# Extra bf16 matmuls added to the tensor engine's stream during the first hop's slots

A Trainium2 kernel in raw Bass, reviewed for correctness before it was run.

## The reference

~~~python
import numpy as np
import jax
import jax.numpy as jnp
def _softmax(x, axis=-1):
    return jax.nn.softmax(x, axis=axis)
def _gelu(x):
    return jax.nn.gelu(x, approximate=True)
def _silu(x):
    return jax.nn.silu(x)
def _sigmoid(x):
    return jax.nn.sigmoid(x)
def _layernorm(x, axis=-1, eps=1e-05):
    m = jnp.mean(x, axis=axis, keepdims=True)
    v = jnp.var(x, axis=axis, keepdims=True)
    return (x - m) / jnp.sqrt(v + eps)
def _scatter_add(tgt, idx, src, axis=0):
    return tgt.at[idx].add(src)
def _segment_sum(src, seg, n):
    return jax.ops.segment_sum(src, seg, n)
kernel_name = 'mk_gnn_preln_d2_gnn_r8_1a0f18'
def setup_inputs(seed: int=0):
    np.random.seed(seed)
    _w = jnp.asarray
    def _rec_inputs():
        import jax
        import jax.numpy as jnp
        _gk = jax.random.key(seed)
        x = -0.0008691 + 1 * jax.random.normal(jax.random.fold_in(_gk, 1), (12500, 128), jnp.float32)
        _s = jax.random.randint(jax.random.fold_in(_gk, 2), (100000,), 0, 12500, jnp.int32)
        _d = jax.random.randint(jax.random.fold_in(_gk, 3), (100000,), 0, 12500, jnp.int32)
        _loop = jnp.arange(12500, dtype=jnp.int32)
        src = jnp.concatenate([_s, _d, _loop])
        dst = jnp.concatenate([_d, _s, _loop])
        _o = jnp.argsort(dst, stable=True)
        src = src[_o]
        dst = dst[_o]
        edge_type_2 = jax.random.randint(jax.random.fold_in(_gk, 12), (212500,), 0, 2, jnp.int32)
        return (x, src, dst, edge_type_2)
    x, src, dst, edge_type_2 = _rec_inputs()
    def _L0_gnn_setup():
        import jax, jax.numpy as jnp
        import numpy as np
        IN_DIM = 128
        OUT_DIM = 128
        N_NODES = 1250
        N_EDGES = 80000
        key = jax.random.key(seed)
        ks = jax.random.split(key, 9)
        X = jax.random.normal(ks[0], (N_NODES, IN_DIM), dtype=jnp.float32)
        edge_index = jax.random.randint(ks[1], (2, N_EDGES), 0, N_NODES, dtype=jnp.int64)
        edge_types = jax.random.randint(ks[2], (N_EDGES,), 0, 2, dtype=jnp.int64)
        s = 1.0 / np.sqrt(IN_DIM)
        W_data = jax.random.uniform(ks[3], (OUT_DIM, IN_DIM), minval=-s, maxval=s, dtype=jnp.float32)
        b_data = jax.random.uniform(ks[4], (OUT_DIM,), minval=-s, maxval=s, dtype=jnp.float32)
        W_control = jax.random.uniform(ks[5], (OUT_DIM, IN_DIM), minval=-s, maxval=s, dtype=jnp.float32)
        b_control = jax.random.uniform(ks[6], (OUT_DIM,), minval=-s, maxval=s, dtype=jnp.float32)
        W_self = jax.random.uniform(ks[7], (OUT_DIM, IN_DIM), minval=-s, maxval=s, dtype=jnp.float32)
        b_self = jax.random.uniform(ks[8], (OUT_DIM,), minval=-s, maxval=s, dtype=jnp.float32)
        return {'X': X, 'edge_index': edge_index, 'edge_types': edge_types, 'W_data': W_data, 'b_data': b_data, 'W_control': W_control, 'b_control': b_control, 'W_self': W_self, 'b_self': b_self}
    _L0_gnn_all = _L0_gnn_setup()
    _L0_gnn_in = {k: v for k, v in _L0_gnn_all.items() if k in ('W_data', 'b_data', 'W_control', 'b_control', 'W_self', 'b_self')}
    del _L0_gnn_all
    def _L1_gnn_setup():
        import jax, jax.numpy as jnp
        import numpy as np
        N = 6250
        E = 80000
        D = 128
        NUM_LAYERS = 2
        key = jax.random.key(seed)
        k1, k2 = jax.random.split(key)
        emb = jax.random.normal(k1, (N, D), dtype=jnp.float32)
        edge_index = jax.random.randint(k2, (2, E), 0, N, dtype=jnp.int64)
        return {'emb': emb, 'edge_index': edge_index}
    _L1_gnn_all = _L1_gnn_setup()
    _L1_gnn_in = {k: v for k, v in _L1_gnn_all.items() if k in ()}
    del _L1_gnn_all
    return {'x': x, 'src': src, 'dst': dst, 'edge_type_2': edge_type_2, 'L0_gnn_W_data': _L0_gnn_in['W_data'], 'L0_gnn_b_data': _L0_gnn_in['b_data'], 'L0_gnn_W_control': _L0_gnn_in['W_control'], 'L0_gnn_b_control': _L0_gnn_in['b_control'], 'L0_gnn_W_self': _L0_gnn_in['W_self'], 'L0_gnn_b_self': _L0_gnn_in['b_self']}
def reference(x, src, dst, edge_type_2, L0_gnn_W_data, L0_gnn_b_data, L0_gnn_W_control, L0_gnn_b_control, L0_gnn_W_self, L0_gnn_b_self):
    import jax
    import jax.numpy as jnp
    def _L0_gnn_ref(X, edge_index, edge_types, W_data, b_data, W_control, b_control, W_self, b_self):
        import jax, jax.numpy as jnp
        import numpy as np
        IN_DIM = 128
        OUT_DIM = 128
        N_NODES = 1250
        N_EDGES = 80000
        src, dst = (edge_index[0], edge_index[1])
        Xs = X[src]
        m_data = Xs @ W_data.T + b_data
        m_ctrl = Xs @ W_control.T + b_control
        msg = jnp.where((edge_types == 0)[:, None], m_data, m_ctrl)
        agg = jax.ops.segment_sum(msg, dst, num_segments=X.shape[0])
        out = agg + (X @ W_self.T + b_self)
        return jax.nn.relu(out)
    def _L1_gnn_ref(emb, edge_index):
        import jax, jax.numpy as jnp
        import numpy as np
        N = 6250
        E = 80000
        D = 128
        NUM_LAYERS = 2
        row, col = (edge_index[0], edge_index[1])
        n = emb.shape[0]
        ones = jnp.ones(row.shape[0], dtype=emb.dtype)
        deg = jax.ops.segment_sum(ones, col, num_segments=n)
        deg_inv_sqrt = jnp.where(deg > 0, jax.lax.rsqrt(deg), 0.0).astype(emb.dtype)
        norm = deg_inv_sqrt[row] * deg_inv_sqrt[col]
        x = emb
        out = x
        for _ in range(NUM_LAYERS):
            msgs = x[row] * norm[:, None]
            x = jax.ops.segment_sum(msgs, col, num_segments=n)
            out = out + x
        return out / (NUM_LAYERS + 1)
    edge_index = jnp.stack([src, dst])
    h = jnp.maximum(_layernorm(x, axis=-1), 0.0)
    x = x + _L0_gnn_ref(h, edge_index, edge_type_2, L0_gnn_W_data, L0_gnn_b_data, L0_gnn_W_control, L0_gnn_b_control, L0_gnn_W_self, L0_gnn_b_self)
    h = jnp.maximum(_layernorm(x, axis=-1), 0.0)
    x = x + _L1_gnn_ref(h, edge_index)
    return x
_drawn_inputs = setup_inputs
def setup_inputs(seed=0):
    import zlib
    import numpy as np
    out = dict(_drawn_inputs(seed))
    spreads = {}
    factors = {'L0_gnn_b_self': 3.353}
    for name, (base, spread) in spreads.items():
        noise = np.random.default_rng([zlib.crc32(name.encode()), seed]).standard_normal(out[name].shape)
        drawn = base * np.exp(spread * noise) if base else spread * noise
        out[name] = jnp.asarray(drawn.astype(out[name].dtype))
    for name, factor in factors.items():
        out[name] = (out[name] * factor).astype(out[name].dtype)
    return out
~~~

## The kernel before

This version passed the check below.

Parts that the change does not touch are left out, as marked.

~~~python
from contextlib import ExitStack
import concourse.bass as bass
from concourse import mybir
P = 128
CHUNKS = 8
GROUP = CHUNKS * P
RING = 4
EARLY = 4
WINDOW = 80
NODE_BLOCKS = 4
BATCH = NODE_BLOCKS * P
PAIR = 2
PAIR_NODES = PAIR * P
MESSAGES = 4
KINDS = 3
LOADS = 5
EDGE_STEP = 24
TILES_AT_ONCE = 4
CELL = 4
CELLS = P // CELL
QUAD = 4
QUADS = CELLS // QUAD
CELL_BANKS = 3
DENSE_BATCHES = 12
DENSE_TILES = DENSE_BATCHES * NODE_BLOCKS
PAIR_TILES = 8
SPLITS = 3
HALVES = 2
PIECES = 7
STEP_BLOCKS = 7
DENSE_SLOTS = 101
CELL_START = 24
CELL_END = 206
XIN = 3
MARGIN = 48
KEPT = 816
FAR = 1 << 20
EPS = 1e-5
HOPS = 2
F32 = mybir.dt.float32
BF16 = mybir.dt.bfloat16
I32 = mybir.dt.int32
ALU = mybir.AluOpType
ACT = mybir.ActivationFunctionType
AX_X = mybir.AxisListType.X
ds = bass.ds
class Steps:
    def __init__(self, engine, semaphore):
        self.engine, self.semaphore, self.done = engine, semaphore, 0
    def then_wait(self, instruction):
        instruction.then_inc(self.semaphore, 1)
        self.done += 1
        self.engine.wait_ge(self.semaphore, self.done)
def gnn_kernel(nc, x, src, dst, edge_type, w_data, b_data, w_control, b_control, w_self, b_self, out):
    n_nodes, features = x.shape
    n_edges = src.shape[0]
    assert features == P
    real_blocks = -(-n_nodes // P)
    whole = n_nodes // P
    tail = n_nodes - whole * P
    total = -(-real_blocks // NODE_BLOCKS)
    padded = total * BATCH
    pairs = real_blocks // PAIR
    load = -(-real_blocks // LOADS)
    assert real_blocks % PAIR == 0 and tail and real_blocks % (PIECES * STEP_BLOCKS) == 0
    tiles = -(-n_edges // (P * P))
    chunks = tiles * P
    groups = chunks // CHUNKS
    last_edge = (tiles - 1) * P * P
    full_rows = (n_edges - last_edge) // P
    odd_edges = n_edges - last_edge - full_rows * P
    last_size = -(-n_edges // P) - (groups - 1) * CHUNKS
    pair_chunks = PAIR_TILES * P
    assert 1 <= last_size <= CHUNKS and tiles > PAIR_TILES and n_nodes < 1 << 14
    def expected(group):
        return group * GROUP * n_nodes / n_edges
    def closed_before(group):
        return max(0, int((expected(group) - MARGIN) // BATCH))
    dense_nodes = DENSE_TILES * P
    first_group = next(g for g in range(groups) if expected(g + 1) + MARGIN >= dense_nodes)
    hop_groups = groups - first_group
    skipped = closed_before(first_group)
    assert skipped == DENSE_BATCHES - 1
    group_of_close = [next((g for g in range(groups - 1) if closed_before(g + 1) > s), groups - 1) for s in range(total)]
    assert (group_of_close[DENSE_BATCHES - 1] + 1) * GROUP + P <= pair_chunks * P
    first_of = [0, groups, groups + hop_groups]
    places = [(0, g) for g in range(groups)] + [(k, g) for k in (1, 2) for g in range(first_group, groups)]
    n_places = len(places)
    def size_of(group):
        return last_size if group == groups - 1 else CHUNKS
    landed_by = []
    for o, (_, group) in enumerate(places):
        landed_by.append((landed_by[o - RING] if o >= RING else 0) + 16 * size_of(group))
    cuts = [[(group_of_close[s], s) for s in range(total)]]
    cuts += [[(max(0, group_of_close[s] - first_group), s) for s in range(skipped, total)] for _ in range(HOPS)]
    first_cut = [0, len(cuts[0]), len(cuts[0]) + len(cuts[1])]
    steps_per_tile = real_blocks // STEP_BLOCKS
    steps_per_hop = DENSE_TILES * steps_per_tile
    step_end = [min(steps_per_hop, -(-(i + 1) * steps_per_hop // DENSE_SLOTS)) for i in range(hop_groups)]
    def slot_of_step(step):
        return next(i for i in range(hop_groups) if step_end[i] > step)
    tile_slot = [slot_of_step((t + 1) * steps_per_tile - 1) for t in range(DENSE_TILES)]
    def spread_out(wanted):
        placed = []
        for slot, s in sorted(wanted):
            placed.append((max(slot, placed[-1][0] + 2 if placed else 0), s))
        return placed
    hop_wanted = [(tile_slot[(s + 1) * NODE_BLOCKS - 1], s) for s in range(DENSE_BATCHES)]
    hop_wanted += [(slot, s) for slot, s in cuts[1] if s >= DENSE_BATCHES]
    events = [spread_out(cuts[0]), spread_out(hop_wanted), spread_out(hop_wanted)]
    event_of = [{s: k * total + i for i, (_, s) in enumerate(events[k])} for k in range(HOPS + 1)]
    def is_dense(k, s):
        return k > 0 and s < DENSE_BATCHES
    turns = [(k, s) for k in range(HOPS + 1) for _, s in events[k] if not is_dense(k, s)]
    turn_of = {place: r for r, place in enumerate(turns)}
    def cut_before(k, i):
        return first_cut[k] + sum(slot < i for slot, _ in cuts[k])
    lowest = [closed_before(g) * BATCH for g in range(groups)]
    highest = []
    for g in range(groups):
        top = cut_before(0, g) * BATCH + KEPT - WINDOW
        if g >= first_group:
            top = min(top, (skipped + cut_before(1, g - first_group) - first_cut[1]) * BATCH + KEPT - WINDOW)
        if g == first_group:
            top = min(top, dense_nodes - 1)
        assert expected(g) + MARGIN <= top
        highest.append(top)
    quads = DENSE_TILES * QUADS
    cell_slots = CELL_END - CELL_START
    def quads_before(i):
        return min(quads, max(0, i - CELL_START) * quads // cell_slots)
    def quads_of_slot(i):
        return range(quads_before(i), quads_before(i + 1))
    def slot_of_quad(quad):
        return next(i for i in range(groups) if quads_before(i + 1) > quad)
    typed_table = nc.dram_tensor("typed_table", (2 * real_blocks * P, P), F32, kind="Internal").ap()
    tables = [typed_table] + [nc.dram_tensor(f"hop_table{n}", (padded, P), F32, kind="Internal").ap() for n in range(HOPS)]
    parts = [nc.dram_tensor(f"parts{n}", (total * NODE_BLOCKS, P, SPLITS * P), BF16, kind="Internal").ap() for n in range(HOPS)]
    own_rows = nc.dram_tensor("own_rows", (real_blocks * P, P), F32, kind="Internal").ap()
    resid = nc.dram_tensor("resid", (padded, P), F32, kind="Internal").ap()
    strips = nc.dram_tensor("strips", (DENSE_TILES, P, real_blocks, P), BF16, kind="Internal").ap()
    edge_pairs = nc.dram_tensor("edge_pairs", (pair_chunks * P, 2), F32, kind="Internal").ap()
    base_dram = nc.dram_tensor("base_dram", (1, groups), I32, kind="Internal").ap()
    ends_dram = nc.dram_tensor("ends_dram", (2, chunks), F32, kind="Internal").ap()
    with ExitStack() as ctx:
        def sbuf(name, shape, dtype=F32):
            return ctx.enter_context(nc.sbuf_tensor(name, [P, *shape], dtype))
        def semaphore(name):
            return ctx.enter_context(nc.semaphore(name))
        def semaphores(name, n):
            return [semaphore(f"{name}{i}") for i in range(n)]
# ... lines 152 to 198 left out
        one_short = sbuf("one_short", [2], BF16)
        identity = sbuf("identity", [P])
        before_cell = sbuf("before_cell", [NODE_BLOCKS, P])
        all_twos = sbuf("all_twos", [P])
        cell_line = sbuf("cell_line", [P])
# ... lines 204 to 235 left out
        def bank(name, n):
            return ctx.enter_context(nc.psum_tensor(name, [P, n, 512], F32))
# ... lines 238 to 242 left out
        edge_bank = sums_bank[:, 1, :]
        small = wide[:, CELL_BANKS, :]
        weights_in = semaphore("weights_in")
        x_in = semaphores("x_in", LOADS)
        src_in = semaphore("src_in")
        type_in = semaphore("type_in")
        dst_in = semaphore("dst_in")
        padded_x = semaphore("padded_x")
        padded_edges = semaphore("padded_edges")
        filled = semaphore("filled")
        limits_made = semaphore("limits_made")
        iota_made = semaphore("iota_made")
        identity_made = semaphore("identity_made")
        lines_made = semaphore("lines_made")
        count_made = semaphore("count_made")
        weights_turned = semaphore("weights_turned")
        weights_copied = semaphore("weights_copied")
        x_measured = semaphore("x_measured")
        variance_ready = semaphore("variance_ready")
        spread_ready = semaphore("spread_ready")
        norm_ready = semaphore("norm_ready")
        step = semaphore("step")
        pool_step = semaphore("pool_step")
        h_ready = semaphore("h_ready")
        h_turned = semaphore("h_turned")
        h_copied = semaphore("h_copied")
        typed_summed = semaphore("typed_summed")
        message_ready = semaphore("message_ready")
        message_stored = semaphores("message_stored", MESSAGES)
        sources_ready = semaphore("sources_ready")
        dst_ready = semaphore("dst_ready")
        min_ready = semaphore("min_ready")
        min_turned = semaphore("min_turned")
        base_made = semaphore("base_made")
        base_stored = semaphore("base_stored")
        base_in = semaphore("base_in")
        edges_turned = semaphore("edges_turned")
        edges_copied = semaphore("edges_copied")
        pairs_made = semaphore("pairs_made")
        pairs_stored = semaphore("pairs_stored")
        worst_ready = semaphore("worst_ready")
        worst_turned = semaphore("worst_turned")
        prepared = semaphore("prepared")
        rows_landed = semaphores("rows_landed", RING)
        hot_ready = semaphore("hot_ready")
        summed = semaphore("summed")
        added = semaphore("added")
        cut_made = semaphore("cut_made")
        index_halved = semaphore("index_halved")
        edges_counted = semaphore("edges_counted")
        cells_placed = semaphore("cells_placed")
        numbers_before_ready = semaphore("numbers_before_ready")
        cells_in = semaphores("cells_in", 2)
        cells_turned = semaphore("cells_turned")
        cells_ready = semaphore("cells_ready")
        strip_hot_ready = semaphore("strip_hot_ready")
        strip_made = semaphore("strip_made")
        strip_kept = semaphore("strip_kept")
        strips_stored = semaphores("strips_stored", 2)
        table_in = semaphores("table_in", PIECES)
        table_used = semaphore("table_used")
        strip_in = semaphores("strip_in", 2 * HALVES)
        strip_used = semaphore("strip_used")
        tile_made = semaphore("tile_made")
        tile_read = semaphore("tile_read")
        xin_in = semaphores("xin_in", XIN)
        own_rows_in = semaphores("own_rows_in", 2)
        stage_turned = semaphore("stage_turned")
        degree_turned = semaphore("degree_turned")
        degree_read = semaphore("degree_read")
        fresh_made = semaphore("fresh_made")
        batch_variance = semaphore("batch_variance")
        batch_root = semaphore("batch_root")
        batch_norm = semaphore("batch_norm")
        batch_step = semaphore("batch_step")
        fresh_ready = semaphore("fresh_ready")
        scaled_ready = semaphore("scaled_ready")
        high_ready = semaphore("high_ready")
        left_ready = semaphore("left_ready")
        middle_ready = semaphore("middle_ready")
        split_ready = semaphore("split_ready")
        resid_ready = semaphore("resid_ready")
# ... lines 325 to 328 left out
        rest_index = semaphore("rest_index")
        rest_landed = semaphores("rest_landed", HOPS + 1)
        rest_hot = semaphore("rest_hot")
        rest_summed = semaphore("rest_summed")
        rest_added = semaphore("rest_added")
        rest_step = semaphore("rest_step")
        rest_done = semaphore("rest_done")
        rest_cleared = semaphore("rest_cleared")
# ... lines 337 to 368 left out
        TURN, PLACE, FETCH, CELLS_TURN = 2, 4, 10, 12
# ... lines 370 to 376 left out
        LAST = 5
# ... lines 378 to 544 left out
        def _(pool):
            pool.memset(one[:, :], 1.0).then_inc(filled, 1)
            pool.memset(one_short[:, :], 1.0).then_inc(filled, 1)
            pool.memset(identity[:, :], 0.0).then_inc(filled, 1)
            pool.iota(iota, pattern=[[1, 512]], base=0, channel_multiplier=0).then_inc(iota_made, 1)
            pool.wait_ge(filled, 3)
            pool.affine_select(out=identity[:, :], in_=identity[:, :], compare_op=ALU.not_equal, fill=1.0,
                               base=0, pattern=[[-1, P]], channel_multiplier=1).then_inc(identity_made, 1)
            pool.memset(all_twos[:, :], 2.0).then_inc(lines_made, 1)
            pool.memset(numbers_before[:, :], 0.0).then_inc(lines_made, 1)
            pool.memset(before_cell[:, :, :], 2.0).then_inc(lines_made, 1)
            pool.wait_ge(lines_made, 3)
            pool.affine_select(out=before_cell[:, :, :], in_=before_cell[:, :, :], compare_op=ALU.is_gt, fill=0.0,
                               base=0, pattern=[[-P, NODE_BLOCKS], [CELL, P]], channel_multiplier=-1).then_inc(lines_made, 1)
            pool.memset(xin[:, :, :], 0.0).then_inc(filled, 1)
# ... lines 560 to 709 left out
        def _(pe):
            pe.wait_ge(identity_made, 1)
            pe.wait_ge(weights_in, 16 * 2 * KINDS)
            for n in range(KINDS):
                last = pe.transpose(turned[:, n * P:(n + 1) * P], weights[:, n * P:(n + 1) * P], identity[:, :])
            last.then_inc(weights_turned, 1)
            def turn_h(i):
# ... lines 717 to 719 left out
                for b in range(PAIR):
                    last = pe.transpose(pair_turned[i % 2][:, b * P:(b + 1) * P], normed[i % 2][:, b * P:(b + 1) * P], identity[:, :])
                last.then_inc(h_turned, 1)
            def type_h(i):
                pe.wait_ge(h_copied, i + 1)
                if i >= 2:
                    pe.wait_ge(message_ready, i - 1)
                for b in range(PAIR):
                    last = pe.matmul(wide[:, i % 2 * PAIR + b, 0:KINDS * P], normed_t[i % 2][:, b * P:(b + 1) * P],
                                     w_all[:, :], start=True, stop=True)
                last.then_inc(typed_summed, 1)
            def turn_edges(n):
                if n == 0:
                    pe.wait_ge(sources_ready, 1)
                    pe.wait_ge(base_made, 2)
                else:
                    pe.wait_ge(edges_copied, n)
                for t in tiles_of_round(n):
                    raw = type_f if n < rounds else dst_f
                    last = pe.transpose(edge_bank[:, t % TILES_AT_ONCE * P:(t % TILES_AT_ONCE + 1) * P], raw[:, t * P:(t + 1) * P], identity[:, :])
                last.then_inc(edges_turned, 1)
            pe.wait_ge(weights_copied, 1)
            turn_h(0)
            for i in range(pairs):
                if i + 1 < pairs:
                    turn_h(i + 1)
                type_h(i)
                if i == EDGE_STEP + 1:
                    pe.wait_ge(min_ready, 1)
                    pe.transpose(edge_bank[0:tiles, 0:P], chunk_min[:, :], identity[:, :])
                    pe.transpose(edge_bank[0:tiles, P:2 * P], dst_f.rearrange("p (k e) -> p k e", k=tiles)[:, :, P - 1], identity[:, :]
                                 ).then_inc(min_turned, 1)
                if edge_round(i) is not None:
                    turn_edges(edge_round(i))
            pe.wait_ge(worst_ready, 1)
            for n in range(KINDS):
                last = pe.transpose(edge_bank[0:1, n * P:(n + 1) * P], worst[:, n:n + 1], identity[:, :])
            last.then_inc(worst_turned, 1)
            def sum_rows(bank, slot, size, hots, columns):
                for c in range(size):
                    last = pe.matmul(sums_bank[:, bank, 0:columns], rows[:, slot, c, :], hots[:, c, :],
                                     start=(c == 0), stop=(c == size - 1))
                return last
            def count_edges(bank, size, hots, columns):
                for c in range(size):
                    upper = hots[:, c, :].bitcast(BF16).rearrange("p (w t) -> p w t", t=2)[:, :, 1]
                    last = pe.matmul(sums_bank[0:1, bank, P:P + columns], one_short[:, 0:1], upper,
                                     start=(c == 0), stop=(c == size - 1))
                return last
            def wait_small(reads):
                for semaphore_of, count in zip((degree_read, numbers_before_ready, cells_ready), reads):
                    if count:
                        pe.wait_ge(semaphore_of, count)
            def turn_degrees(s, row, reads):
                wait_small(reads)
                for b in range(held(s)):
                    last = pe.matmul(small[:, b:b + 1], row[0:1, b * P:(b + 1) * P], one[0:1, 0:1], start=True, stop=True)
                last.then_inc(degree_turned, 1)
            def turn_sums(r, s, columns, read):
                if r:
                    pe.wait_ge(fresh_made, read)
                for b in range(held(s)):
                    last = pe.transpose(turned[:, b * P:(b + 1) * P], columns[:, b * P:(b + 1) * P], identity[:, :])
                last.then_inc(stage_turned, 1)
            pe.wait_ge(prepared, 1)
            flag = pe.value_load(uneven[0:1, 0:1], min_val=0, max_val=1)
            with pe.If(flag > 0):
                for k in range(HOPS + 1):
                    with pe.Fori(0, groups) as g:
                        landed = g * (16 * CHUNKS) + 16 * CHUNKS
                        pe.compute_val(landed)
                        pe.wait_ge(prepared, 1)
                        pe.wait_ge(rest_landed[k], landed)
                        with pe.Fori(0, real_blocks) as w:
                            pe.wait_ge(rest_hot, g * real_blocks + w + (k * groups * real_blocks + 1))
                            last = sum_rows(0, 0, CHUNKS, wide_hot, P)
                            if k == 0:
                                last = count_edges(0, CHUNKS, wide_hot, P)
                            last.then_inc(rest_summed, 1)
                    pe.wait_ge(rest_done, (k + 1) * groups + 1)
                    for s in range(total):
                        if k == 0:
                            turn_degrees(s, all_degrees[:, s * BATCH:(s + 1) * BATCH], (s, 0, 0))
                        n = k * total + s
                        turn_sums(n, s, all_sums[:, s * BATCH:(s + 1) * BATCH], n)
                pe.nop()
            with pe.Else():
                def sum_group(o):
                    k, group = places[o]
                    slot = o % RING
                    pe.wait_ge(hot_ready, o + 1)
                    if o >= 2:
                        pe.wait_ge(added, o - 1)
                    pe.wait_ge(rows_landed[slot], landed_by[o])
                    last = sum_rows(o % 2, slot, size_of(group), hot[:, slot, :, :], WINDOW)
                    if k == 0:
                        last = count_edges(o % 2, size_of(group), hot[:, slot, :, :], WINDOW)
                    last.then_inc(summed, 1)
                def make_cells(quad):
                    pe.wait_ge(strip_hot_ready, quad + 1)
                    for w in range(QUAD):
                        nth = quad * QUAD + w
                        if nth >= CELL_BANKS:
                            pe.wait_ge(strip_kept, nth - CELL_BANKS + 1)
                        pe.matmul(wide[:, nth % CELL_BANKS, 0:real_blocks * CELL], quad_low[quad % 2][:, w, :], quad_hot[quad % 2][:, w, :],
                                  start=True, stop=True).then_inc(strip_made, 1)
                def place_cells(s, reads):
                    wait_small(reads)
                    pe.wait_ge(degree_read, s + 1)
                    for b in range(NODE_BLOCKS):
                        pe.matmul(small[:, 16:17], before_cell[:, b, :], batch_degree[:, b:b + 1], start=(b == 0), stop=(b == NODE_BLOCKS - 1))
                    for b in range(NODE_BLOCKS):
                        last = pe.matmul(small[:, 17:18], all_twos[:, :], batch_degree[:, b:b + 1], start=(b == 0), stop=(b == NODE_BLOCKS - 1))
                    last.then_inc(edges_counted, 1)
                def turn_cells(s, reads):
                    wait_small(reads)
                    pe.wait_ge(cells_in[s % 2], 16 * (s // 2 + 1))
                    for n in range(2):
                        last = pe.transpose(small[:, (2 + n) * P:(3 + n) * P], cell_rows[s % 2][:, :, n], identity[:, :])
                    last.then_inc(cells_turned, 1)
                def dense_step(k, step_of_hop):
                    tile, within = divmod(step_of_hop, steps_per_tile)
                    nth = (k - 1) * DENSE_TILES + tile
                    half, within_half = divmod(within, steps_per_tile // HALVES)
                    piece, within_piece = divmod(within, steps_per_tile // PIECES)
                    place = (nth * HALVES + half) % (2 * HALVES)
                    if within == 0:
                        if nth >= 4:
                            pe.wait_ge(tile_read, nth - 3)
                        elif nth == 0:
                            pe.wait_ge(strip_kept, DENSE_TILES * CELLS)
                            pe.wait_ge(degree_read, total)
                    if within_half == 0:
                        pe.wait_ge(strip_in[place], 16 * ((nth * HALVES + half) // (2 * HALVES) + 1))
                    if tile == 0 and within_piece == 0:
                        pe.wait_ge(table_in[piece], 16 * k)
                    for b in range(within * STEP_BLOCKS, (within + 1) * STEP_BLOCKS):
                        last = pe.matmul(wide[:, nth % 4, 0:SPLITS * P], strip_ring[tile % 2][:, b, :], table_parts[:, b, :],
                                         start=(b == 0), stop=(b == real_blocks - 1))
                        if tile == DENSE_TILES - 1 and (b + 1) % (real_blocks // PIECES) == 0 and b < real_blocks - 1:
                            last.then_inc(table_used, 1)
                    if within == steps_per_tile - 1:
                        last.then_inc(tile_made, 1)
                    elif (within + 1) % (steps_per_tile // HALVES) == 0:
                        last.then_inc(strip_used, 1)
                for k in range(HOPS + 1):
                    for i in range(slots_of(k) + LAST):
                        if i < slots_of(k):
                            sum_group(first_of[k] + i)
                        if k == 0 and i < groups:
                            for quad in quads_of_slot(i):
                                make_cells(quad)
                        elif k and i < hop_groups:
                            for j in steps_of_slot(i):
                                dense_step(k, j)
                        turning = event_at(k, i - 2)
                        if turning and not is_dense(k, turning[1]):
                            n, s = turning
                            r = turn_of[k, s]
                            j = next(first_cut[k] + j for j, (_, cut) in enumerate(cuts[k]) if cut == s)
                            pe.wait_ge(cut_made, j + 1)
                            if k == 0:
                                turn_degrees(s, degrees[j % 2], small_reads(i, TURN))
                            before = event_of[turns[r - 1][0]][turns[r - 1][1]] + 1 if r else 0
                            turn_sums(r, s, sums[:, j % 2, :], before)
                        placing, fetched = event_at(k, i - PLACE), event_at(k, i - CELLS_TURN)
                        if k == 0 and placing and placing[1] < DENSE_BATCHES:
                            place_cells(placing[1], small_reads(i, PLACE))
                        if k == 0 and fetched and fetched[1] < DENSE_BATCHES:
                            turn_cells(fetched[1], small_reads(i, CELLS_TURN))
                pe.nop()
        @block.vector
        def _(dve):
            chain = Steps(dve, step)
            done = chain.then_wait
            dve.memset(x_all[:, whole * P:real_blocks * P], 0.0).then_inc(padded_x, 1)
            for raw, value in ((raw_src, 0), (raw_type, 0), (raw_dst, FAR)):
                dve.memset(raw[:, (tiles - 1) * P:tiles * P], value).then_inc(padded_edges, 1)
            dve.wait_ge(iota_made, 1)
            dve.tensor_copy(count_up, iota).then_inc(count_made, 1)
            dve.tensor_scalar(cell_line[:, :], iota[:, 0:P], P, None, ALU.mult).then_inc(count_made, 1)
            def measure(statistics, values, n):
                for b in range(n):
                    last = dve.bn_stats(statistics[:, b, :], values[:, b * P:(b + 1) * P])
                return last
            for n in range(LOADS):
                dve.wait_ge(x_in[n], 16 * (1 + (n == LOADS - 1)))
                first, end = n * load, min((n + 1) * load, real_blocks)
                measure(bn[:, first:end, :], x_all[:, first * P:end * P], end - first).then_inc(x_measured, 1)
            dve.wait_ge(weights_turned, 1)
            dve.tensor_copy(w_all[:, :], turned[:, 0:KINDS * P]).then_inc(weights_copied, 1)
            dve.wait_ge(x_measured, LOADS)
            def variances(statistics, mean, difference, square, into, ready, wait):
                dve.tensor_tensor(mean, statistics[:, :, 1], statistics[:, :, 4], ALU.add)
                dve.tensor_tensor(square, statistics[:, :, 2], statistics[:, :, 5], ALU.add)
                wait(dve.tensor_tensor(difference, statistics[:, :, 1], statistics[:, :, 4], ALU.subtract))
                wait(dve.scalar_tensor_tensor(out=difference, in0=difference, scalar=0.25, in1=difference,
                                              op0=ALU.mult, op1=ALU.mult))
                wait(dve.scalar_tensor_tensor(out=square, in0=square, scalar=1.0 / P, in1=difference,
                                              op0=ALU.mult, op1=ALU.add))
                dve.tensor_scalar(into, square, EPS, None, ALU.add).then_inc(ready, 1)
            variances(bn, means, skew, squares, spread, variance_ready, done)
            dve.wait_ge(spread_ready, 1)
            done(dve.reciprocal(rstd, spread))
            dve.scalar_tensor_tensor(out=shift, in0=means, scalar=-0.5, in1=rstd, op0=ALU.mult, op1=ALU.mult).then_inc(norm_ready, 1)
            biases = b_all[:, :].unsqueeze(1).to_broadcast([P, PAIR, KINDS * P])
            def add_biases(i):
                if i >= MESSAGES:
                    dve.wait_ge(message_stored[i % MESSAGES], 32 * (i // MESSAGES))
                dve.wait_ge(typed_summed, i + 1)
                dve.tensor_tensor(messages[i % MESSAGES], wide[:, i % 2 * PAIR:(i % 2 + 1) * PAIR, 0:KINDS * P], biases, ALU.add
                                  ).then_inc(message_ready, 1)
            def find_bases():
                dve.wait_ge(min_turned, 1)
                by_chunk = edge_bank[0:tiles, 0:P]
                done(dve.tensor_reduce(group_min[0:tiles, :], by_chunk.rearrange("k (g c) -> k g c", c=CHUNKS), AX_X, ALU.min))
                dve.tensor_scalar(group_base[0:tiles, :], group_min[0:tiles, :], float(n_nodes - 1), 0.0, ALU.min, ALU.max
                                  ).then_inc(base_made, 1)
                dve.tensor_copy(chunk_ends[0:tiles, :, :], edge_bank[0:tiles, 0:2 * P].rearrange("k (a c) -> k a c", a=2)
                                ).then_inc(base_made, 1)
            for i in range(pairs):
                add_biases(i)
                if i == EDGE_STEP:
                    dve.wait_ge(dst_ready, 1)
                    dve.tensor_reduce(chunk_min[:, :], dst_f.rearrange("p (k e) -> p k e", k=tiles), AX_X, ALU.min
                                      ).then_inc(min_ready, 1)
                if i == EDGE_STEP + 1:
                    find_bases()
                n = edge_round(i)
                if n is not None:
                    columns = slice(tiles_of_round(n)[0] * P, (tiles_of_round(n)[-1] + 1) * P)
                    dve.wait_ge(edges_turned, n + 1)
                    dve.tensor_copy((index if n < rounds else local)[:, columns], edge_bank[:, 0:columns.stop - columns.start]
                                    ).then_inc(edges_copied, 1)
            dve.wait_ge(edges_copied, 2 * rounds)
            dve.tensor_copy(scratch[0], local[:, 0:pair_chunks]).then_inc(step, 1)
            dve.wait_ge(base_in, 64)
            by_group = local[:, :].rearrange("p (g c) -> p g c", c=CHUNKS)
            dve.wait_ge(step, chain.done + 1)
            chain.done += 1
            done(dve.tensor_tensor(by_group, by_group, base_all[:, :].unsqueeze(2).to_broadcast([P, groups, CHUNKS]), ALU.subtract))
            inside = x_all[:, 0:chunks]
            steps_up = x_all[:, chunks:chunks + pair_chunks]
            rises = x_all[:, chunks + pair_chunks:chunks + 2 * pair_chunks]
            dve.wait_ge(h_ready, pairs)
            dve.tensor_single_scalar(scratch[0], scratch[0], 2, ALU.logical_shift_right).then_inc(step, 1)
            chain.done += 1
            done(dve.scalar_tensor_tensor(out=inside, in0=local[:, :], scalar=float(FAR // 2), in1=local[:, :], op0=ALU.is_lt, op1=ALU.mult))
            dve.tensor_reduce(worst[:, 0:1], inside, AX_X, ALU.max)
            done(dve.tensor_tensor(steps_up[:, 0:pair_chunks - 1], scratch[0][:, 1:pair_chunks], scratch[0][:, 0:pair_chunks - 1], ALU.subtract))
            dve.tensor_reduce(worst[:, 1:2], steps_up[:, 0:pair_chunks - 1], AX_X, ALU.min)
            ordered = dst_f[:, 0:pair_chunks].rearrange("p (k e) -> p k e", k=PAIR_TILES)
            rise = rises[:, 0:PAIR_TILES * (P - 1)].rearrange("p (k e) -> p k e", k=PAIR_TILES)
# ... lines 973 to 1002 left out
            def take_degrees(s, placed):
# ... lines 1004 to 1007 left out
                dve.wait_ge(degree_turned, s + 1)
                degree = small[:, 0:blocks]
                dve.tensor_copy(batch_degree[:, 0:blocks], degree)
                dve.tensor_scalar(linked_now, degree, 0.0, None, ALU.is_gt)
# ... lines 1012 to 1114 left out
            with dve.Else():
# ... lines 1116 to 1172 left out
                def take_places(s):
# ... lines 1174 to 1177 left out
                    dve.wait_ge(edges_counted, s + 1)
                    dve.tensor_tensor(cell_first[:, s % 2, :], small[:, 16:17], numbers_before[:, :], ALU.add).then_inc(cells_placed, 1)
                    dve.wait_ge(cells_placed, s + 1)
                    dve.tensor_tensor(numbers_before[:, :], small[:, 17:18], numbers_before[:, :], ALU.add).then_inc(numbers_before_ready, 1)
                def take_cells(s):
                    dve.wait_ge(cells_turned, s + 1)
                    dve.scalar_tensor_tensor(out=cell_low[:, s * P:(s + 1) * P], in0=small[:, 2 * P:3 * P], scalar=-float(s * P * P),
                                             in1=cell_line[:, :], op0=ALU.add, op1=ALU.subtract)
                    dve.tensor_copy(cell_key[:, s * P:(s + 1) * P], small[:, 3 * P:4 * P]).then_inc(cells_ready, 1)
                def read_tile(k, tile):
                    nth = (k - 1) * DENSE_TILES + tile
# ... lines 1189 to 1234 left out
_INS = ["x", "src", "dst", "edge_type_2", "L0_gnn_W_data", "L0_gnn_b_data", "L0_gnn_W_control",
        "L0_gnn_b_control", "L0_gnn_W_self", "L0_gnn_b_self"]
def kernel(**inputs):
# ... lines 1238 to 1242 left out
    for name in _INS:
        a = _np.ascontiguousarray(inputs[name])
        arrays[f"in_{name}"] = a
        args.append(nc.dram_tensor(f"in_{name}", a.shape, mybir.dt.from_np(a.dtype), kind="ExternalInput").ap())
    out = nc.dram_tensor("out", arrays["in_x"].shape, F32, kind="ExternalOutput").ap()
# ... lines 1248 to 1251 left out
~~~

## The change

The change keeps the tensor engine busy through the first pass, where each slot holds only a short burst of real matmuls, so that its clock stays at the high rate. After every quad of cells, and once more per slot, it issues `FILL` = 12 bf16 matmuls whose result nobody uses. The operands are constants already in SBUF (`identity` and `before_cell` read as bf16). The output goes to columns 32 to 255 of the `small` bank, which no other product uses in the first pass.

~~~diff
--- before.py
+++ after.py
@@ -33,8 +33,9 @@
 CELL_END = 206
 XIN = 3
 MARGIN = 48
 KEPT = 816
+FILL = 12
 FAR = 1 << 20
 EPS = 1e-5
 HOPS = 2
 F32 = mybir.dt.float32
@@ -822,8 +823,13 @@
                         if nth >= CELL_BANKS:
                             pe.wait_ge(strip_kept, nth - CELL_BANKS + 1)
                         pe.matmul(wide[:, nth % CELL_BANKS, 0:real_blocks * CELL], quad_low[quad % 2][:, w, :], quad_hot[quad % 2][:, w, :],
                                   start=True, stop=True).then_inc(strip_made, 1)
+                ones = identity[:, :].bitcast(BF16)[:, 0:P]
+                moved = before_cell[:, :, :].rearrange("p b n -> p (b n)").bitcast(BF16)
+                def fill(n):
+                    for _ in range(n):
+                        pe.matmul(small[:, 32:2 * P], ones, moved[:, 0:2 * P - 32], start=True, stop=True)
                 def place_cells(s, reads):
                     wait_small(reads)
                     pe.wait_ge(degree_read, s + 1)
                     for b in range(NODE_BLOCKS):
@@ -868,8 +874,10 @@
                             sum_group(first_of[k] + i)
                         if k == 0 and i < groups:
                             for quad in quads_of_slot(i):
                                 make_cells(quad)
+                                fill(FILL)
+                            fill(FILL)
                         elif k and i < hop_groups:
                             for j in steps_of_slot(i):
                                 dense_step(k, j)
                         turning = event_at(k, i - 2)
~~~

## The check

The check is the build for the chip, then a run in the instruction-level simulator with its race detector on. The run must end, and the outputs must be finite and agree with the reference within bounds. The ways it can end:

A. it passes
B. a data race: two accesses to the same memory (SBUF, PSUM or DRAM) that nothing orders, a PSUM bank conflict among them
C. a semaphore race: a wait that different increments can meet, or an increment or clear that is not ordered with a wait and can change what the wait sees
D. deadlock or hang: instructions wait on each other for ever, whether the build finds the cycle, the simulator stops, or the run times out
E. NaN or inf turns up in an output or on the way
F. wrong values: finite, but they differ from the reference by more than the check allows
G. a read of memory that was never written or still holds another tile's data, or an access out of bounds
H. the build refuses the kernel: no space, an operand or instruction that the hardware rules do not allow, or a check of the builder such as low-precision accumulation
I. the chip stops the program with an error

## The review, before the run

**Least trusted place: the output of `fill`.** `small = wide[:, CELL_BANKS, :]` is one 2 KiB bank, bank 3 of `wide`. Its users in hop 0 are:
- `turn_degrees`, columns 0:4, read by the vector engine in `take_degrees`.
- `place_cells`, columns 16 and 17, read in `take_places`.
- `turn_cells`, columns 256:512, read in `take_cells`.

`fill` writes 32:256, so no byte is shared. The bank is shared, and so are all four partition quadrants, because every product here has 128 output rows.

The Trainium skill's page "PSUM — Partial Sum Buffer" says a tensor-engine write collides with a vector access in the same bank and quadrant even at disjoint columns. The old code respects this. Every earlier hop-0 write to `small` starts with `wait_small(reads)`, which waits on `degree_read`, `numbers_before_ready` and `cells_ready` together. `turn_degrees` would not need the last two if bytes were all that mattered. `fill` has no wait at all.

**Does another wait order it?** Take an event at slot e.
- In slot e+2 PE runs `turn_degrees` and increments `degree_turned`. The vector engine may then read `small[:, 0:blocks]` twice or more (`tensor_copy` into `batch_degree`, `is_gt` into `linked_now`).
- PE goes on to `turn_sums`, then to slot e+3. There it meets only the waits of `sum_group`: `hot_ready` ≥ o+1, `added` ≥ o-1 and the landed rows.
- `added` ≥ o-1 covers the sums up to place o-2. It does not cover a degree read that follows the previous slot's turn. `hot_ready` covers that read only if the vector engine builds this hot matrix after the read, and no visible line requires it.
- `make_cells` waits on `strip_hot_ready` and `strip_kept`, neither of which visibly follows these reads.
- `fill(FILL)` then runs, ahead of the next `wait_small`. In e+4, `place_cells` needs an explicit `degree_read` ≥ s+1, which shows that the earlier waits do not supply this order.

The same gap follows `place_cells`, whose reads are columns 16 and 17 in two instructions with a wait between. It also follows `turn_cells`, whose reads cover 256 columns. With 25 degree batches and 12 dense ones there are many windows, and 208 slots plus 384 quads give 592 calls, or 7104 filler matmuls. Overlap in time is likely too, not only absence of order.

**Accumulation bits.** `start=True` clears the bits of the whole bank. The four-matmul groups in `place_cells` are issued without a `fill` between them, and the other hop-0 products in `small` are single shots. `dense_step` accumulates in bank 3 only for k ≥ 1, after the last `fill` in PE order. Safe.

**Shapes and dtypes.** `identity` as bf16 is [128, 256], cut to 128 columns. `before_cell` flattens to 512 fp32, or 1024 bf16, cut to 224. The output is 256-32 = 224 columns of fp32, inside one bank. Both operands are bf16. Legal.

**Contents.** The fp32 words are 0, 1 or 2, so their bf16 halves are 0, 1 or 2. No NaN arises, and the result is never read.

**Input order.** PE waits for `identity_made`. `before_cell` is finished by Pool with `lines_made` = 4. The shown PE code has no direct wait on it, and `fill` reads it earlier than `place_cells` did. The `prepared` and `hot_ready` waits come first and probably cover it, but the lines are left out. This is a second, smaller suspicion of the same kind.

**Bank 3 from the prologue.** `type_h` and `add_biases` used it, but `worst_ready` and `prepared` come after the vector engine's last message read. Safe.

**Semaphores and deadlock.** `fill` neither waits nor increments, so all counts are unchanged and no cycle can form. The uneven path in `pe.If` does not call it.

**Values.** No live column is overwritten, so the arithmetic result should match if the run is allowed to finish.

The remaining way to pass is that the detector compares bytes only, or that left-out vector code happens to order each read before the next `hot_ready`. Neither fits the care taken with `wait_small`.

Chances: A 0.19, B 0.74, C 0.01, D 0.01, E 0.01, F 0.01, G 0.01, H 0.01, I 0.01.

Forecast: B

## The result

The version failed with a data race.

~~~text
PsumBankConflict: PSUM bank conflict (core 0): PE WRITE(wide) and the earlier DVE READ(wide) both use PSUM bank 7, partitions 0-31, and nothing orders them: the earlier instruction is DVE instruction #249 and engine PE is only synchronized with DVE instructions through #242. Two engines may not access one 2048-byte PSUM bank within the same 32-partition quadrant at the same time, reads included and whether or not their bytes overlap (here partitions 0-127 on DVE and 0-127 on PE): the bank is one single-ported RAM per partition and the hardware does not arbitrate. On trn2 the NEFF runs to completion and NRT reports TRAINIUM_NC_ERROR_TYPE_PSUM_COLLISION (NRT_EXEC_COMPLETED_WITH_ERR, code 1004), a colliding read can return corrupted data and a colliding Activation or DVE write is mostly dropped; measured for every pairing of a PE write, an Activation read or write and a DVE read or write in one block, clean across quadrants and across banks. Order the two with a semaphore wait, or put them on different banks. (neuron-cc's scheduler fences such pairs, in a pass concourse does not run; Tile serializes the accesses to each PSUM bank.)
Prior Instruction I-47197 : DVE TensorScalarPtr out=[dt.float32@batch_spread_set+4:[[8, 128], [1, 4]]] in=[dt.float32@wide_set+1536:[[2048, 128], [1, 4]], 1] op0=AluOpType.max reverse0=False op1=AluOpType.bypass reverse1=False apply_transpose=False is_tensor_scalar_addr=False is_scalar_tensor_tensor=False is_tensor_tensor_scan=False negate_second_output=False  update:S[degree_read]++1
Current Instruction I-18194 :  PE Matmult out=[dt.float32@wide_set+1568:[[2048, 128], [1, 224]]] in=[dt.bfloat16@before_cell_set:[[1024, 128], [1, 224]], dt.bfloat16@identity_set:[[256, 128], [1, 128]]] start_tensor_calc=True stop_tensor_calc=True tile_size=(128, 128) tile_position=(0, 0) 
~~~

## The repair

A later version passed the same check. Against the failing version:

~~~diff
--- before.py
+++ after.py
@@ -28,19 +28,19 @@
 HALVES = 2
 PIECES = 7
 STEP_BLOCKS = 7
 DENSE_SLOTS = 101
 CELL_START = 24
 CELL_END = 206
 XIN = 3
 MARGIN = 48
 KEPT = 816
-FILL = 12
+FILL = 36
 FAR = 1 << 20
 EPS = 1e-5
 HOPS = 2
 F32 = mybir.dt.float32
 BF16 = mybir.dt.bfloat16
 I32 = mybir.dt.int32
 ALU = mybir.AluOpType
 ACT = mybir.ActivationFunctionType
 AX_X = mybir.AxisListType.X
@@ -820,21 +820,23 @@
                     pe.wait_ge(strip_hot_ready, quad + 1)
                     for w in range(QUAD):
                         nth = quad * QUAD + w
                         if nth >= CELL_BANKS:
                             pe.wait_ge(strip_kept, nth - CELL_BANKS + 1)
                         pe.matmul(wide[:, nth % CELL_BANKS, 0:real_blocks * CELL], quad_low[quad % 2][:, w, :], quad_hot[quad % 2][:, w, :],
                                   start=True, stop=True).then_inc(strip_made, 1)
                 ones = identity[:, :].bitcast(BF16)[:, 0:P]
                 moved = before_cell[:, :, :].rearrange("p b n -> p (b n)").bitcast(BF16)
-                def fill(n):
-                    for _ in range(n):
-                        pe.matmul(small[:, 32:2 * P], ones, moved[:, 0:2 * P - 32], start=True, stop=True)
+                def fill(o):
+                    if o:
+                        pe.wait_ge(added, o)
+                    for _ in range(FILL):
+                        pe.matmul(sums_bank[:, (o + 1) % 2, 2 * P:4 * P], ones, moved[:, 0:2 * P], start=True, stop=True)
                 def place_cells(s, reads):
                     wait_small(reads)
                     pe.wait_ge(degree_read, s + 1)
                     for b in range(NODE_BLOCKS):
                         pe.matmul(small[:, 16:17], before_cell[:, b, :], batch_degree[:, b:b + 1], start=(b == 0), stop=(b == NODE_BLOCKS - 1))
                     for b in range(NODE_BLOCKS):
                         last = pe.matmul(small[:, 17:18], all_twos[:, :], batch_degree[:, b:b + 1], start=(b == 0), stop=(b == NODE_BLOCKS - 1))
                     last.then_inc(edges_counted, 1)
                 def turn_cells(s, reads):
@@ -869,20 +871,19 @@
                     elif (within + 1) % (steps_per_tile // HALVES) == 0:
                         last.then_inc(strip_used, 1)
                 for k in range(HOPS + 1):
                     for i in range(slots_of(k) + LAST):
                         if i < slots_of(k):
                             sum_group(first_of[k] + i)
                         if k == 0 and i < groups:
                             for quad in quads_of_slot(i):
                                 make_cells(quad)
-                                fill(FILL)
-                            fill(FILL)
+                            fill(i)
                         elif k and i < hop_groups:
                             for j in steps_of_slot(i):
                                 dense_step(k, j)
                         turning = event_at(k, i - 2)
                         if turning and not is_dense(k, turning[1]):
                             n, s = turning
                             r = turn_of[k, s]
                             j = next(first_cut[k] + j for j, (_, cut) in enumerate(cuts[k]) if cut == s)
                             pe.wait_ge(cut_made, j + 1)
~~~

## Which parts matter

Each of these was run through the same check:

- only the part of the repair at lines 37 to 37 (from `FILL = 12`) of the failing version: failed with a data race, as before
- only the part of the repair at lines 829 to 831 (from `def fill(n):`) of the failing version: deadlocked ("DeadlockException: Deadlock detected! / simulate(): machine quiescent with 41 timeline(s) still parked — deadlock: /   core 0 I-13198: parked on SemWait { wait: SyncWait { sync_type: semaphore, id: 193, ant_name: Some("batch_variance"), wait_mode: sem_ge_imm, wait_value: Some(1), wait_reg: None }, receive_overhead_ns: 8 }")
- only the part of the repair at lines 878 to 879 (from `fill(FILL)`) of the failing version: failed with a data race, as before
- the repair without its part at lines 37 to 37 (from `FILL = 12`) of the failing version: passed the check
- the repair without its part at lines 829 to 831 (from `def fill(n):`) of the failing version: failed with a data race, as before
- the repair without its part at lines 878 to 879 (from `fill(FILL)`) of the failing version: deadlocked ("DeadlockException: Deadlock detected! / simulate(): machine quiescent with 52 timeline(s) still parked — deadlock: /   core 0 I-13198: parked on SemWait { wait: SyncWait { sync_type: semaphore, id: 193, ant_name: Some("batch_variance"), wait_mode: sem_ge_imm, wait_value: Some(1), wait_reg: None }, receive_overhead_ns: 8 }")

## Why

**The fault.** `fill` writes `small[:, 32:2 * P]` with no wait of its own. `small` is `wide[:, CELL_BANKS, :]`, and `CELL_BANKS` is 3, so it starts at element 3 × 512 = 1536 of each `wide` row. The tool's two operands match this.

- The earlier access is a vector read at `wide_set+1536`, four columns wide, which carries `update:S[degree_read]++1`. This is the read of the degrees that `turn_degrees` left in `small[:, b:b + 1]`.
- The later access is the filler matmul at `wide_set+1568`, which is 1536 + 32, with 224 columns.

No byte is shared, but the bank is, and both accesses use partitions 0-127.

**Order of events.** In a slot that turns a batch, the tensor engine issues `turn_degrees`, which ends in `last.then_inc(degree_turned, 1)`. The vector engine waits for `degree_turned` and then reads `small`. The tensor engine continues to the next slot.

There `sum_group` waits on `hot_ready`, `added` and `rows_landed`, and `make_cells` waits on `strip_hot_ready` and `strip_kept`. The filler follows. In hop 0 the tensor engine's waits on `degree_read` are in `wait_small` and `place_cells`, and the filler calls neither. The tool states the gap: "the earlier instruction is DVE instruction #249 and engine PE is only synchronized with DVE instructions through #242".

**What removes it.** The new `fill(o)` changes two things together. It writes `sums_bank[:, (o + 1) % 2, 2 * P:4 * P]`, and it first runs `pe.wait_ge(added, o)` when `o` is not 0.

In slot `o` of hop 0, `sum_group` has just used bank `o % 2`. The filler takes the other bank, last summed by place `o - 1`. `sum_group(o + 1)` waits for `added` ≥ `o` before it writes that same bank, so the filler adopts the bank's existing rule. Columns 256 to 511 stay clear of 0:80 and 128:208, and the next sum there begins with a start flag.

This is a cure. The fillers still write PSUM, now behind a wait in every slot but slot 0, and the same detector accepts them.

**What the runs of parts decide.**
- `FILL = 36` has no part in it. Alone it still races, and the repair without it passes.
- The new function and the new call `fill(i)` are needed together.
- The new call with the old function still races, with `FILL` at 12 or 36.
- The new function with the old calls deadlocks, because `FILL` becomes the count waited for. `CELL_START` is 24, so slot 0 has no quads and its only call is `fill(12)` or `fill(36)`. At that point in the tensor engine's code only `sum_group(0)` has been issued. The sums that could raise `added` to 12 or 36 come later in the same stream. The `batch_variance` wait in the message is then most likely a consequence.

**Not settled.** No run separates the new bank from the new wait, or the dropped per-quad call from the new argument. Moving the output without the wait, or keeping `small` behind waits for all its readers, was not run. The message does not say which batch, or whether a per-quad or a per-slot filler, was caught. Conflicts with the reads after `place_cells` and `turn_cells` were not reported; only one conflict was printed.

## On a chip

Yes, whenever the two accesses overlap in time. The Trainium skill's page "PSUM — Partial Sum Buffer" says that a tensor-engine write and a vector read in one bank and quadrant collide even at disjoint columns: the run ends with status 1004 and colliding readers mostly get wrong data, a smaller share of it for smaller reads; here the read, four columns wide, is of the node degrees. Whether they overlap on a given run is not shown.

## The review in hindsight

The forecast was right, and the reported pair is of the first kind the review traced, a degree read after `turn_degrees` against the next filler; the read caught is neither of the two the review named but a `max` into `batch_spread`, in lines left out. The deciding step was to treat the bank as the unit instead of the columns ("no byte is shared. The bank is shared"). It then followed the tensor engine from `turn_degrees` to the next slot's filler and listed each wait it meets there.

One step was weaker than it sounds. The review said that the explicit `degree_read` wait in `place_cells` "shows that the earlier waits do not supply this order". A wait can be redundant, so its presence is only a hint. The tool's count of synchronized instructions, #242 against #249, is what proves the gap for this pair.

The smaller suspicion, that `before_cell` might be read before it was finished, is closed by the later run: the repaired filler still reads `before_cell` in slot 0 of hop 0 without a new wait for it, and passes. The further windows after `place_cells` and `turn_cells` remain unconfirmed.

## What to carry to other kernels

When matmuls with an unused result are added, their output still occupies a PSUM bank. List every vector or scalar access to that bank and quadrant, and find the wait that orders each one with the new write; free columns do not remove the conflict. The repair here took a bank whose next real writer already has a wait and placed that same wait before the filler. Check as well that no accumulation group is open in that bank, since a filler's start flag clears the bank's written bits. When a function's argument changes meaning from a repeat count to a semaphore count, change every call with it: the new function with the old calls deadlocked here.
